# A change to a kernel

A Trainium2 kernel in raw Bass. Each change is traced through the code before it is run; then its result is given, and at the end why.

## The inputs

From the reference program:

~~~python
kernel_name = 'mk_metaformer_d2_conv_nchw384_2a48f6'
~~~

The reference program's inputs, by name, type and shape:

~~~text
x: float32 [8, 384, 32, 32]
L0_conv_in_proj_w: float32 [1536, 384]
L0_conv_conv_w: float32 [768, 3]
L0_conv_conv_b: float32 [768]
L0_conv_x_proj_w: float32 [56, 768]
L0_conv_dt_proj_w: float32 [768, 24]
L0_conv_dt_proj_b: float32 [768]
L0_conv_A_log: float32 [768, 16]
L0_conv_D: float32 [768]
L0_conv_out_proj_w: float32 [384, 768]
L0_ffn_W1: float32 [1536, 384]
L0_ffn_b1: float32 [1536]
L0_ffn_W2: float32 [384, 1536]
L0_ffn_b2: float32 [384]
L1_conv_offset: float32 [48, 2]
L1_ffn_W1: float32 [1536, 384]
L1_ffn_b1: float32 [1536]
L1_ffn_W2: float32 [384, 1536]
L1_ffn_b2: float32 [384]
~~~

## The kernel

This version passes the check below. Parts that the changes do not touch are left out, as marked.

~~~python
import concourse.bass as bass
from concourse import mybir
from contextlib import ExitStack
F32 = mybir.dt.float32
BF16 = mybir.dt.bfloat16
F32R = mybir.dt.float32r
ALU = mybir.AluOpType
ACT = mybir.ActivationFunctionType
AX = mybir.AxisListType
P = 128
B, DM, HW = 8, 384, 1024
CT = DM // P
DI = 2 * DM
KT = DI // P
NS = 16
DTR = (DM + 15) // 16
T = 512
NCHUNK = B * HW // T
STEPS = KT * NS
BC = 2 * NS
SLOTS = 12
BANKS = 4
BX, BY, BZ = 0, 1, 2
XROWS, XBC = 64, 32
GROUP = 4
POOL_N, POOL_LAG = (0, 1, 2, 4, 5, 7, 9, 10), 5
PE_N, TURN_N, SCALE_AHEAD, SCALED = (5, 7, 11, 13, 14, 15), (11, 13), 5, 2
SUM_AT = (4, 4, 8, 5, 10, 9, 10, 12, 11, 12, 15, 14, 13, 14, 15, 15)
COPY_Y, TURN_Y_AT, GATED_Y_AT = 5, (29, 38, 56, 73, 81, 1), (33, 42, 60, 76, 85, 2)
Y_IN = (BX, BZ, BY, BX, BX, BZ)
OUT_AT, OUT_PER = (0, 3, 11), (3, 3, 1)
OUT_IN, RES_AT = (BX, BY, BX), (13, 14, 22)
LAST_OUT_IN, EARLY_OUT_AT, LATE_OUT_AT = (BX, BY, BZ), (88, 82, 84), (89, 90, 91)
X_SUM_AT = 86
MEAN_AT, CENTER_AT, SQUARE_AT, VAR_AT, RSTD_AT, SCALE_AT = 18, 21, 25, 25, 31, 28
GATE_AT, GATE_IN = (20, 22, 37, 49, 62, 70), (BX, BZ, BY, BX, BY, BZ)
IN_AT, IN_IN = (28, 33, 34, 39, 45, 47), (BY, BZ, BX, BX, BY, BZ)
# ... lines 38 to 47 stand in the diff
TURN_B_AT, COPY_B_AT = 80, 90
DIAG_AT = (91, 94, 4, 9, 2, 7)
HALO_AT = 20
def later(c, first=0):
    return not isinstance(c, int) or c > first
def by_pool(c, q):
    k, n = q // NS, q % NS
    return len(POOL_N) * (KT * c + k) + len([m for m in POOL_N if m <= n])
def by_vector(c, q):
    k, n = q // NS, q % NS
    return (NS - len(POOL_N)) * (KT * c + k) + len([m for m in range(n + 1) if m not in POOL_N])
def by_drive(c, q):
    k, n = q // NS, q % NS
    return (NS - len(PE_N)) * (KT * c + k) + len([m for m in range(n + 1) if m not in PE_N])
def by_pe(c, q):
    k, n = q // NS, q % NS
    return len(PE_N) * (KT * c + k) + len([m for m in PE_N if m <= n])
def diag_n():
    return [n for n in PE_N if n not in TURN_N]
def diag_order():
    return sorted(range(len(diag_n())), key=lambda i: ((DIAG_AT[PE_N.index(diag_n()[i])] + NS) % STEPS, i))
def by_turn(c, q):
    k, n = q // NS, q % NS
    return len(TURN_N) * (KT * c + k) + TURN_N.index(n)
def by_sum(s, n):
    return s - n + sorted(range(NS), key=lambda m: (SUM_AT[m], m)).index(n) + 1
def out_at(m, k):
    return OUT_AT[m] + k // OUT_PER[m] + (m == 0 and k == KT - 1)
def b_row(n):
    return len([m for m in range(n) if m not in PE_N])
def b_rows(j):
    return [n for n in range(GROUP * j, GROUP * (j + 1)) if n not in PE_N]
class Lead:
    def __init__(self, nc, ctx):
        def sb(name, shape):
            return ctx.enter_context(nc.sbuf_tensor(f"{name}_lead", shape, F32))
        def sem(name):
            return ctx.enter_context(nc.semaphore(f"{name}_lead"))
        self.wsum, self.wmean = sb("wsum", [P, 2, GROUPS]), sb("wmean", [P, 2, GROUPS])
        self.one, self.eps = sb("one", [P, 1]), sb("eps", [P, 1])
# ... lines 88 to 92 left out
        at += CT * HW * 4
        self.w2 = nc.alloc_sbuf_tensor_at("w2", [P, MT, DM], F32R, offset=at)
        self.raw2 = nc.alloc_sbuf_tensor_at("raw2", [P, MT, DM], F32, offset=at)
        self.w1_in = [sem(f"w1_in{q}") for q in range(GROUPS)]
        self.x_first = [sem(f"x_first{h}") for h in range(HALVES)]
        self.w2_in, self.x_summed, self.x_stored = sem("w2_in"), sem("x_summed"), sem("x_stored")
        self.mean_full, self.centered, self.squared, self.var_full = (
            sem("mean_full"), sem("centered"), sem("squared"), sem("var_full"))
        self.ln_read, self.rstd_done, self.normed = sem("ln_read"), sem("rstd_done"), sem("normed")
        self.summed, self.sums_full, self.means_done, self.signed1 = (
            sem("summed"), sem("sums_full"), sem("means_done"), sem("signed1"))
def mixer(nc, x, x1, bc, in_wT, conv_w, conv_b, xp_wT, dt_wT, dt_b, A_log, D, out_wT, lead, W1T, W2T):
    with ExitStack() as ctx:
        def sb(name, shape, dt=F32):
            return ctx.enter_context(nc.sbuf_tensor(name, shape, dt))
        def bank(name):
            return ctx.enter_context(nc.psum_tensor(name, [P, T], F32))
        def sem(name):
            return ctx.enter_context(nc.semaphore(name))
        w_in = sb("w_in", [P, CT, 2 * DI])
        xn = sb("xn", [P, 2, CT, T])
        u = [sb("u0", [P, KT, T])]
        acc = sb("acc", [P, 3, T])
        xres = sb("xres", [P, CT, T])
        u.append(sb("u1", [P, KT, T]))
        w_out = sb("w_out", [P, KT, DM])
        w_x = sb("w_x", [P, KT, XROWS])
        w_dt = sb("w_dt", [DTR, DI])
        cw = sb("cw", [P, KT, 3])
        cb = sb("cb", [P, KT])
        dtb = sb("dtb", [P, KT])
        dskip = sb("dskip", [P, KT])
        aneg = sb("aneg", [P, KT, NS])
        ident = sb("ident", [P, P])
        mean_w = sb("mean_w", [P, 1])
        diag_d = sb("diag_d", [P, KT, P])
        eps_c = sb("eps_c", [P, 1])
        halo = sb("halo", [P, KT, 2])
        halo_mid = sb("halo_mid", [P, KT, 1])
# ... lines 132 to 138 stand in the diff
        b_t = sb("b_t", [P, 2, T // P, NS])
        diag_b = sb("diag_b", [P, len(diag_n()), T])
        dbu_t = sb("dbu_t", [P, SCALED, T])
        b_rep = sb("b_rep", [P, NS - len(PE_N), T])
        c_rep = sb("c_rep", [P, NS, T])
        slot = sb("slot", [P, SLOTS, T])
        carry = sb("carry", [P, STEPS])
        gate = sb("gate", [P, 2, T])
        yt = sb("yt", [P, T])
        state = ctx.enter_context(nc.psum_tensor("state", [P, BANKS, T], F32))
        ysum = bank("ysum")
        pg = [bank("px"), bank("py"), bank("pz")]
        px, py, pz = pg
# ... lines 152 to 158 stand in the diff
            sem("gap_set"), sem("consts"), sem("const_step"), sem("a_set"), sem("a_exp"), sem("diag_set"))
        halo_in, halo_step, halo_set = sem("halo_in"), sem("halo_step"), sem("halo_set")
        x_loaded = [sem("x_loaded0"), sem("x_loaded1")]
        xres_loaded, x_stored = sem("xres_loaded"), lead.x_stored
        mean_full, centered, squared, var_full = sem("mean_full"), sem("centered"), sem("squared"), sem("var_full")
        ln_done, rstd_done, normed = sem("ln_done"), sem("rstd_done"), sem("normed")
        in_full, in_read, conv_part, conv_done = sem("in_full"), sem("in_read"), sem("conv_part"), sem("conv_done")
        u_done = sem("u_done")
# ... lines 167 to 173 stand in the diff
        exp_done, scan_done, mult_done, pool_mult_done = sem("exp_done"), sem("scan_done"), sem("mult_done"), sem("pool_mult_done")
        red_done, carried = sem("red_done"), sem("carried")
        yt_copied, y_full, gated = sem("yt_copied"), sem("y_full"), sem("gated")
        z_full, z_read = sem("z_full"), sem("z_read")
        out_full, res_done = sem("out_full"), sem("res_done")
        block = ctx.enter_context(nc.Block())
        assert CT == 3
        XV = x.rearrange("b (t p) s -> b p t s", p=P)
        X1V = x1.rearrange("b (t p) s -> b p t s", p=P)
        @block.sync
        def _(sp):
            sp.dma_start(xn[:, 0], XV[0, :, :, 0:T]).then_inc(x_loaded[0], 16)
            sp.dma_start(w_in[:, :, 0:DI], in_wT.rearrange("(t p) n -> p t n", p=P)[:, :, 0:DI]).then_inc(in_w_in, 16)
            for o, i in ((cw, conv_w), (aneg, A_log)):
                sp.dma_start(o[:], i.rearrange("(t p) j -> p t j", p=P)).then_inc(params_in, 16)
            for o, i in ((cb, conv_b), (dtb, dt_b), (dskip, D)):
                sp.dma_start(o[:], i.rearrange("(t p) -> p t", p=P), allow_slow_non_contiguous=True).then_inc(params_in, 16)
            xw = xp_wT.rearrange("(t p) n -> p t n", p=P)
            sp.dma_start(w_x[:, :, XBC:], xw[:, :, DTR:]).then_inc(x_w_in, 16)
            sp.dma_start(w_x[:, :, 0:DTR], xw[:, :, 0:DTR]).then_inc(x_w_in, 16)
            sp.dma_start(w_dt[:], dt_wT).then_inc(dt_w_in, 16)
            sp.dma_start(xn[:, 1], XV[0, :, :, T:]).then_inc(x_loaded[1], 16)
            sp.dma_start(w_in[:, :, DI:], in_wT.rearrange("(t p) n -> p t n", p=P)[:, :, DI:]).then_inc(gate_w_in, 16)
            sp.dma_start(w_out[:], out_wT.rearrange("(t p) n -> p t n", p=P)).then_inc(out_w_in, 16)
            def load_x(image, c, h):
                sp.wait_ge(z_full, KT * (c + 1))
                sp.dma_start(xn[:, h], XV[image, :, :, h * T:(h + 1) * T]).then_inc(x_loaded[h], 16)
            def load_res(b, h):
                c = 2 * b + h
                if not isinstance(c, int) or c < NCHUNK - 1:
                    sp.wait_ge(var_full, c + 2)
                else:
                    sp.wait_ge(x_stored, 16 * c)
                nc.sync.sem_inc(res_free, 1)
                sp.dma_start(xres[:], XV[b, :, :, h * T:(h + 1) * T]).then_inc(xres_loaded, 16)
            def store(b, h):
                c = 2 * b + h
                sp.wait_ge(res_done, CT * (c + 1))
                sp.dma_start(X1V[b, :, :, h * T:(h + 1) * T], xres[:]).then_inc(x_stored, 16)
            def spread_b(d, h, j):
# ... lines 214 to 220 left out
                if later(d):
# ... lines 222 to 224 left out
            def spread_c(d, h, j):
                n = GROUP * j
                if later(d):
# ... lines 228 to 241 left out
            def chunk(b, h, before, after, more):
# ... lines 243 to 248 left out
                if after:
# ... lines 250 to 258 left out
            sp.wait_ge(z_full, KT * NCHUNK)
# ... lines 260 to 266 left out
            sp.wait_ge(out_full, CT * (NCHUNK - 1))
# ... lines 268 to 271 left out
        def _(pe):
            mm = nc.tensor.matmul
            mean = mean_w[:, 0:1].broadcast_to([P, P])
            def norm_mean(d, h, image):
                pe.wait_ge(x_loaded[h], 16 * (image + 1))
                if later(d, 1):
                    pe.wait_ge(res_done, CT * (d - 2) + 2)
                if isinstance(d, int) and d == 1:
                    pe.wait_ge(dt_read, 2)
# ... lines 281 to 288 left out
            def in_proj(d, h, m):
                if m == 0:
                    pe.wait_ge(normed, d + 1)
                if m == 1 and later(d):
                    pe.wait_ge(u_copied, KT * (d - 1) + 3)
                if m == 2 and later(d):
# ... lines 295 to 297 left out
                if m == 4:
                    if later(d):
# ... lines 300 to 302 left out
                if m == 5:
                    if later(d):
# ... lines 305 to 307 left out
                for t in range(CT):
                    last = mm(pg[IN_IN[m]][:], w_in[:, t, m * P:(m + 1) * P], xn[:, h, t], start=t == 0, stop=t == CT - 1)
# ... lines 310 to 316 left out
            def dt_proj(d, m):
                if m == 0:
                    pe.wait_ge(xp_read, d + 1)
                    if later(d):
                        pe.wait_ge(z_read, KT * (d - 1) + 4)
                if m == 1 and later(d):
                    pe.wait_ge(gated, KT * (d - 1) + 3)
                if m == 2 and later(d):
                    pe.wait_ge(u_copied, KT * (d - 1) + 5)
                if m == 3:
                    pe.wait_ge(dt_read, KT * d + 1)
                if m == 4:
                    if later(d):
# ... lines 330 to 334 left out
                mm(pg[DT_IN[m]][:], w_dt[:, m * P:(m + 1) * P], xp[0:DTR, :], start=True, stop=True).then_inc(dt_full, 1)
            def gate_proj(c, h, k):
                more = not isinstance(c, int) or c < NCHUNK - 1
                if k == 0:
                    if later(c):
                        pe.wait_ge(res_done, CT * c)
                    else:
                        pe.wait_ge(dt_read, EARLY)
                if k == 1:
                    pe.wait_ge(dt_read, KT * c + 6)
# ... lines 345 to 354 left out
                if k == 4:
                    if more:
                        pe.wait_ge(dt_read, KT * (c + 1) + 2)
                    else:
                        pe.wait_ge(gated, KT * c + 3)
                if k == 5:
                    if more:
                        pe.wait_ge(dt_read, KT * (c + 1) + 3)
                    else:
                        pe.wait_ge(u_copied, KT * c + 5)
                for t in range(CT):
                    last = mm(pg[GATE_IN[k]][:], w_in[:, t, DI + k * P:DI + (k + 1) * P], xn[:, h, t], start=t == 0, stop=t == CT - 1)
                last.then_inc(z_full, 1)
            def out_proj(c, h, m, ks, banks=OUT_IN):
                for k in ks:
# ... lines 370 to 380 left out
                    mm(pg[banks[m]][:], w_out[:, k, m * P:(m + 1) * P], u[h][:, k], start=k == 0, stop=False)
                    if k == KT - 1:
                        pe.wait_ge(xres_loaded, 16 * (c + 1))
                        mm(pg[banks[m]][:], ident[:], xres[:, m], start=False, stop=True).then_inc(out_full, 1)
            def sum_state(c, k, n):
                first, final = by_sum(n, n) == 1, by_sum(n, n) == NS
                if first and later(KT * c + k):
# ... lines 388 to 392 left out
                for j in range(T // P):
                    cols = slice(j * P, (j + 1) * P)
                    last = mm(ysum[:, cols], slot[:, (NS * k + n) % SLOTS, cols], ident[:], start=first and j == 0,
                              stop=final, is_transpose=True, skip_group_check=True)
                last.then_inc(red_done, 1)
            def bank_free(q):
                if q % NS in POOL_N:
                    pe.wait_ge(scan_done, STEPS * (NCHUNK - 1) + q + 1)
                else:
                    pe.wait_ge(mult_done, by_vector(NCHUNK - 1, q))
            def lead_mean(h):
                bank_free(STEPS - BANKS + h)
                pe.wait_ge(lead.x_summed, 2)
                mm(norm_bank[h], mean, xs[:, h], start=True, stop=True).then_inc(lead.mean_full, 1)
# ... lines 407 to 416 left out
            def turn_y(c, h, k):
                more = not isinstance(c, int) or c < NCHUNK - 1
                y = pg[Y_IN[k]] if more or k < KT - 1 else late_y
# ... lines 420 to 432 left out
                if k == 3:
                    if more:
                        pe.wait_ge(dt_read, KT * (c + 1) + 4)
# ... lines 436 to 451 left out
            def turn_u(c, k):
# ... lines 453 to 455 left out
                if k == 1:
                    pe.wait_ge(dt_read, KT * c + 5)
# ... lines 458 to 461 left out
                if k == 4:
                    if not isinstance(c, int) or c < NCHUNK - 1:
# ... lines 464 to 472 left out
            def turn_b(d):
                if later(d):
                    pe.wait_ge(u_copied, KT * d)
                else:
                    pe.wait_ge(dt_read, 3)
# ... lines 478 to 482 left out
            def drive(b, h, q):
# ... lines 484 to 493 left out
                elif later(STEPS * c + q, BANKS - 1):
# ... lines 495 to 506 left out
            def scan(b, h, before, after):
                c = 2 * b + h
                d = c + 1
                for q in range(STEPS):
                    if not after and q == STEPS - 1:
# ... lines 512 to 518 left out
                    if (q + BANKS) % NS in PE_N:
                        if q + BANKS < STEPS:
                            drive(b, h, q + BANKS)
                        elif after:
                            drive(b + h, 1 - h, q + BANKS - STEPS)
                    for k in range(KT):
                        if q == TURN_U_AT[k] and (after or k > 0):
                            turn_u(c if k > 0 else d, k)
                    if after and q == TURN_B_AT:
# ... lines 528 to 536 left out
                    for k in range(KT):
                        if q == DT_AT[k] and (after or k >= EARLY):
                            dt_proj(d if k < EARLY else c, k)
                        if q == GATE_AT[k]:
                            gate_proj(c, h, k)
                        if after and q == IN_AT[k]:
                            in_proj(d, 1 - h, k)
                    if after and q == MEAN_AT:
                        norm_mean(d, 1 - h, b + h)
                    if after and q == VAR_AT:
                        norm_var(d)
                    if after and q == XP_AT:
                        x_proj(d, 1 - h)
                    if not after:
# ... lines 551 to 567 left out
            for m in range(EARLY):
# ... lines 569 to 576 left out
            for i in range(0, NCHUNK // 2 - 1):
# ... lines 578 to 580 left out
            for n in sorted(range(NS), key=lambda m: (SUM_AT[m], m)):
                if SUM_AT[n] >= NS:
                    sum_state(NCHUNK - 1, KT - 1, n)
            lead_mean(1)
            turn_y(NCHUNK - 1, 1, KT - 1)
            lead_var(0)
            lead_var(1)
            out_proj(NCHUNK - 1, 1, 0, (KT - 1,), LAST_OUT_IN)
            out_proj(NCHUNK - 1, 1, 1, (KT - 1,), LAST_OUT_IN)
            lead_total()
            out_proj(NCHUNK - 1, 1, 2, (KT - 1,), LAST_OUT_IN)
        @block.scalar
        def _(act):
            af = nc.scalar.activation
            def norm_square(d, h):
                act.wait_ge(centered, d + 1)
                if later(d, 1):
                    act.wait_ge(x_stored, 16 * (d - 1))
                af(sq[:], xn[:, h], ACT.Square).then_inc(squared, 1)
            def norm_rstd(d):
                act.wait_ge(var_full, d + 1)
                af(py[:], py[:], ACT.Ln, bias=eps_c[:, 0:1]).then_inc(ln_done, 1)
                act.wait_ge(ln_done, d + 1)
                af(py[:], py[:], ACT.Exp, scale=-0.5).then_inc(rstd_done, 1)
            def conv_in(d, h, m, image):
                act.wait_ge(in_full, KT * d + m + 1)
                if later(KT * d + m, 2):
                    act.wait_ge(u_done, KT * d + m - 2)
                j = m % 3
                ps = pg[IN_IN[m]]
                if h == 0:
                    if m == 0 and later(d):
                        act.wait_ge(halo_set, image + 1)
                    af(halo[:, m], ps[:, T - 2:], ACT.Copy).then_inc(halo_in, 1)
                    af(acc[:, j], ps[:], ACT.Identity, bias=cb[:, m:m + 1], scale=cw[:, m, 2:3]).then_inc(in_read, 1)
                else:
                    if m == 0:
                        act.wait_ge(halo_set, image + 1)
                    for col in range(2):
                        af(acc[:, j, col:col + 1], ps[:, col:col + 1], ACT.Identity, bias=halo_bias[:, m, col:col + 1],
                           scale=cw[:, m, 2:3])
                    af(acc[:, j, 2:], ps[:, 2:], ACT.Identity, bias=cb[:, m:m + 1], scale=cw[:, m, 2:3]).then_inc(in_read, 1)
            def conv_silu(d, h, m):
                act.wait_ge(conv_done, KT * d + m + 1)
                if m == 0 and later(d, 1):
                    act.wait_ge(out_full, CT * (d - 1))
                af(u[h][:, m], acc[:, m % 3], ACT.Silu).then_inc(u_done, 1)
            def copy_xp(d):
                act.wait_ge(xp_full, d + 1)
                if later(d):
                    act.wait_ge(bc_stored, 16 * d)
                    act.wait_ge(dt_full, KT * d)
                    act.wait_ge(b_turned, d)
                af(xp[0:XROWS, :], pz[0:XROWS, :], ACT.Copy).then_inc(xp_read, 1)
            def store_bc(d, h):
                act.wait_ge(xp_read, d + 1)
# ... lines 637 to 653 stand in the diff
                    act.wait_ge(gated, KT * c + k - 1)
                af(gate[:, k % 2], pg[GATE_IN[k]][:], ACT.Silu).then_inc(z_read, 1)
            def decay(b, h, k, n):
                c = 2 * b + h
                q = NS * k + n
                s = STEPS * c + q
                if n == 0:
                    act.wait_ge(dt_done, KT * c + k + 1)
                if n in PE_N:
                    if later(s, SLOTS - 1):
                        act.wait_ge(red_done, by_sum(s - SLOTS, (n - SLOTS) % NS))
                    af(slot[:, q % SLOTS], dt[:, k], ACT.Exp, scale=aneg[:, k, n:n + 1]).then_inc(exp_done, 1)
                    return
                if (q < BANKS) == (h == 1):
                    act.wait_ge(carried, STEPS * (b + h) + q - BANKS + 1)
                elif later(s, BANKS - 1):
                    if (n - BANKS) % NS in POOL_N:
                        act.wait_ge(scan_done, s - BANKS + 1)
                    else:
                        act.wait_ge(mult_done, by_vector(c, q - BANKS) if q >= BANKS else by_vector(c - 1, q - BANKS + STEPS))
                af(state[:, (NS * k + n) % BANKS], dt[:, k], ACT.Exp, scale=aneg[:, k, n:n + 1]).then_inc(exp_done, 1)
            def keep_state(b, q):
                if q % NS in POOL_N:
                    act.wait_ge(scan_done, STEPS * 2 * b + q + 1)
                    last = slot[:, q % SLOTS, T - 1:T]
                else:
                    act.wait_ge(mult_done, by_vector(2 * b, q))
                    last = state[:, q % BANKS, T - 1:T]
                af(carry[:, q:q + 1], last, ACT.Copy).then_inc(carried, 1)
            def residual(c, m, banks=OUT_IN):
                act.wait_ge(out_full, CT * c + m + 1)
                af(xres[:, m], pg[banks[m]][:], ACT.Copy).then_inc(res_done, 1)
            def copy_u(c, k):
                act.wait_ge(u_turned, KT * c + k + 1)
                if later(KT * c + k):
                    act.wait_ge(scaled, len(TURN_N) * (KT * c + k))
                    act.wait_ge(pe_dbu_done, by_pe(c, NS * (k - 1) + diag_n()[-1]))
                af(dtu_t[:], pz[:], ACT.Copy).then_inc(u_copied, 1)
            def copy_b(d, h):
                act.wait_ge(b_turned, d + 1)
                if later(d, 1):
# ... lines 695 to 698 left out
            def set_diag(d, h, i):
                n = diag_n()[i]
                act.wait_ge(b_copied, d + 1)
                if later(d):
                    act.wait_ge(pe_dbu_done, by_pe(d - 1, STEPS - NS + n))
                for j in range(T // P):
                    last = af(diag_b[:, i, j * P:(j + 1) * P], ident[:], ACT.Copy, scale=b_t[:, h, j, n:n + 1])
                last.then_inc(diag_b_set, 1)
            def scale_u(c, h, q):
# ... lines 708 to 714 left out
                elif later(c):
                    act.wait_ge(pe_dbu_done, by_pe(c - 1, turns[at - SCALED]))
                for j in range(T // P):
                    cols = slice(j * P, (j + 1) * P)
                    last = af(dbu_t[:, at % SCALED, cols], dtu_t[:, cols], ACT.Copy, scale=b_t[:, h, j, n:n + 1])
                last.then_inc(scaled, 1)
            def lead_square(h):
                act.wait_ge(lead.centered, h + 1)
                act.wait_ge(mult_done, by_vector(NCHUNK - 1, STEPS - 1))
                act.wait_ge(pool_mult_done, by_pool(NCHUNK - 1, STEPS - 1))
                af(c_rep[:, CT * h:CT * (h + 1)], lead.xn[:, :, h * T:(h + 1) * T], ACT.Square).then_inc(lead.squared, 1)
            def lead_rstd(h):
                act.wait_ge(lead.var_full, h + 1)
                af(ln[:, h], norm_bank[h], ACT.Ln, bias=lead.eps[:, 0:1]).then_inc(lead.ln_read, 1)
                act.wait_ge(lead.ln_read, h + 1)
                af(norm_bank[h], ln[:, h], ACT.Exp, scale=-0.5).then_inc(lead.rstd_done, 1)
            def lead_sign(q):
                cols = slice(q * (HID // GROUPS), (q + 1) * (HID // GROUPS))
                act.wait_ge(lead.means_done, GROUPS)
                af(lead.w1[:, :, cols], lead.raw1[:, :, cols], ACT.Sign, bias=lead.wmean[:, 0, q:q + 1]).then_inc(lead.signed1, 1)
            def copy_y(c, k):
                act.wait_ge(red_done, STEPS * c + NS * (k + 1))
                if later(KT * c + k):
                    act.wait_ge(y_full, KT * c + k)
                af(yt[:], ysum[:], ACT.Copy).then_inc(yt_copied, 1)
            def scan(b, h, before, after):
                c = 2 * b + h
                d = c + 1
                for q in range(STEPS):
                    if h == 0 and q >= BANKS:
                        keep_state(b, q - BANKS)
                    if h == 1 and q < BANKS:
                        keep_state(b, STEPS - BANKS + q)
                    decay(b, h, q // NS, q % NS)
                    if q % NS == COPY_Y:
                        if q >= NS:
                            copy_y(c, q // NS - 1)
                        elif before:
                            copy_y(c - 1, KT - 1)
                    for m in range(CT):
                        if before and q == RES_AT[m]:
                            residual(c - 1, m)
                    for k in range(KT):
                        if q == COPY_U_AT[k] and (after or k > 0):
                            copy_u(c if k > 0 else d, k)
                    if (q + SCALE_AHEAD) % NS in TURN_N:
                        scale_u(c, h, q + SCALE_AHEAD)
                    if after and q == COPY_B_AT:
                        copy_b(d, 1 - h)
                    for i in range(len(diag_n())):
                        if q == DIAG_AT[PE_N.index(diag_n()[i])]:
                            if q < NS:
                                if before:
                                    set_diag(c, h, i)
                            elif after:
                                set_diag(d, 1 - h, i)
                    if after and q == SQUARE_AT:
                        norm_square(d, 1 - h)
                    if after and q == RSTD_AT:
                        norm_rstd(d)
# ... lines 775 to 781 stand in the diff
                    for g in range(len(SILU_AT)):
                        if q == SILU_AT[g]:
                            if after:
                                for m in SILU_CONV[g]:
# ... lines 786 to 791 stand in the diff
                        store_bc(d, 1 - h)
            act.wait_ge(consts, 1)
            norm_square(0, 0)
            nc.scalar.preload_act_table_set("natural_log_exp_and_others")
            norm_rstd(0)
            act.wait_ge(params_in, 16 * 5)
            af(aneg[:], aneg[:], ACT.Exp).then_inc(a_exp, 1)
            act.wait_ge(a_set, 1)
            for g in range(0, KT, 3):
                for m in range(g, g + 3):
# ... lines 802 to 813 stand in the diff
            copy_u(0, 0)
            scan(0, 0, False, True)
            for i in range(0, NCHUNK // 2 - 1):
                scan(i, 1, True, True)
                scan(i + 1, 0, True, True)
            scan(B - 1, 1, True, False)
            copy_y(NCHUNK - 1, KT - 1)
            lead_square(0)
            lead_square(1)
            lead_rstd(0)
            lead_rstd(1)
            for m in range(CT):
                residual(NCHUNK - 1, m, LAST_OUT_IN)
            lead_sign(0)
        @block.gpsimd
        def _(pool):
            tt = nc.gpsimd.tensor_tensor
            nc.gpsimd.memset(ident[:], 0.0).then_inc(const_step, 1)
            nc.gpsimd.memset(eps_c[:], 1e-6)
            nc.gpsimd.memset(mean_w[:], 1.0 / DM)
            nc.gpsimd.memset(lead.one[:], 1.0)
            nc.gpsimd.memset(lead.eps[:], 1e-5)
            pool.wait_ge(const_step, 1)
            nc.gpsimd.affine_select(out=ident[:], in_=ident[:], compare_op=ALU.not_equal, fill=1.0, base=0,
# ... lines 838 to 846 stand in the diff
                if later(KT * c + k, 1):
                    pool.wait_ge(u_turned, KT * c + k - 1)
                    pool.wait_ge(dbu_done, (NS - len(PE_N)) * (KT * c + k - 1))
                tt(dtu[:, k % 2], dt[:, k], u[h][:, k], ALU.mult).then_inc(dtu_done, 1)
            def drive(c, k, n):
                q = NS * k + n
                s = STEPS * c + q
                if n == 0:
                    pool.wait_ge(dtu_done, KT * c + k + 1)
                if k == 0 and n == b_rows(n // GROUP)[0]:
                    pool.wait_ge(b_in[n // GROUP], 16 * (c + 1))
                if later(s, SLOTS - 1):
                    pool.wait_ge(red_done, by_sum(s - SLOTS, (n - SLOTS) % NS))
                tt(slot[:, q % SLOTS], dtu[:, k % 2], b_rep[:, b_row(n)], ALU.mult).then_inc(dbu_done, 1)
            def pool_times_c(b, h, q):
                c = 2 * b + h
                n = q % NS
                pool.wait_ge(scan_done, STEPS * c + q + 1)
                if q < NS:
                    pool.wait_ge(c_in[n // GROUP], 16 * (c + 1))
                if h == 0:
                    pool.wait_ge(carried, STEPS * b + q + 1)
                tt(slot[:, q % SLOTS], slot[:, q % SLOTS], c_rep[:, n], ALU.mult).then_inc(pool_mult_done, 1)
# ... lines 870 to 876 stand in the diff
                tt(xs, xs, lead.xn[:, 2].rearrange(by_half, h=2), ALU.add).then_inc(lead.x_summed, 1)
            def halo_terms(image):
                pool.wait_ge(halo_in, KT * (image + 1))
                tt(halo_bias[:], cw[:, :, 0:1].broadcast_to([P, KT, 2]), halo[:], ALU.mult)
                tt(halo_mid[:], cw[:, :, 1:2], halo[:, :, 1:2], ALU.mult).then_inc(halo_step, 1)
                pool.wait_ge(halo_step, 2 * image + 1)
                tt(halo_bias[:, :, 0:1], halo_bias[:, :, 0:1], halo_mid[:], ALU.add).then_inc(halo_step, 1)
                pool.wait_ge(halo_step, 2 * image + 2)
                tt(halo_bias[:], halo_bias[:], cb[:].unsqueeze(2).broadcast_to([P, KT, 2]), ALU.add).then_inc(halo_set, 1)
            def scan(b, h, before, after):
                c = 2 * b + h
                for q in range(STEPS):
                    if q % NS not in PE_N:
                        drive(c, q // NS, q % NS)
                    if q >= POOL_LAG and (q - POOL_LAG) % NS in POOL_N:
                        pool_times_c(b, h, q - POOL_LAG)
                    if before and q < POOL_LAG and (q - POOL_LAG) % NS in POOL_N:
# ... lines 894 to 902 stand in the diff
                        if q // NS + 1 < KT:
# ... lines 904 to 911 stand in the diff
                scan(i, 1, True, True)
                scan(i + 1, 0, True, True)
            scan(B - 1, 1, True, False)
            for q in range(STEPS - POOL_LAG, STEPS):
                if q % NS in POOL_N:
                    pool_times_c(B - 1, 1, q)
        @block.vector
        def _(dve):
            v = nc.vector
            def norm_center(d, h, image):
                dve.wait_ge(mean_full, d + 1)
                dve.wait_ge(x_loaded[h], 16 * (image + 1))
                v.tensor_tensor(xn[:, h], xn[:, h], py[:].unsqueeze(1).broadcast_to([P, CT, T]), ALU.subtract).then_inc(centered, 1)
            def norm_scale(d, h):
                dve.wait_ge(rstd_done, d + 1)
                v.tensor_tensor(xn[:, h], xn[:, h], py[:].unsqueeze(1).broadcast_to([P, CT, T]), ALU.mult).then_inc(normed, 1)
            def conv(d, m):
                a, ps = acc[:, m % 3], pg[IN_IN[m]]
                dve.wait_ge(in_read, KT * d + m + 1)
                v.scalar_tensor_tensor(a[:, 1:], ps[:, 0:T - 1], cw[:, m, 1:2], a[:, 1:], ALU.mult, ALU.add).then_inc(conv_part, 1)
                dve.wait_ge(conv_part, KT * d + m + 1)
                v.scalar_tensor_tensor(a[:, 2:], ps[:, 0:T - 2], cw[:, m, 0:1], a[:, 2:], ALU.mult, ALU.add).then_inc(conv_done, 1)
            def recur(b, h, k, n):
                c = 2 * b + h
                q = NS * k + n
                s = STEPS * c + q
                dve.wait_ge(exp_done, s + 1)
                if n in PE_N:
                    dve.wait_ge(pe_dbu_done, by_pe(c, q))
                else:
                    dve.wait_ge(dbu_done, by_drive(c, q))
                if h == 1 and q == 0:
                    dve.wait_ge(carried, STEPS * (b + 1) - BANKS)
                if h == 1 and q == STEPS - BANKS:
                    dve.wait_ge(carried, STEPS * (b + 1))
                to = slot[:, q % SLOTS] if n in POOL_N else state[:, q % BANKS]
                decay, drive = state[:, q % BANKS], slot[:, q % SLOTS]
                if n in PE_N:
                    decay, drive = drive, decay
                v.tensor_tensor_scan(to, decay, drive, carry[:, q:q + 1] if h else 0.0,
                                     ALU.mult, ALU.add).then_inc(scan_done, 1)
# ... lines 953 to 958 left out
            def gated_y(c, h, k):
                dve.wait_ge(y_full, KT * c + k + 1)
                dve.wait_ge(z_read, KT * c + k + 1)
                y = late_y if isinstance(c, int) and KT * c + k == KT * NCHUNK - 1 else pg[Y_IN[k]][:]
# ... lines 963 to 972 left out
            def lead_sum(q):
                dve.wait_ge(lead.w1_in[q], 16)
                cols = slice(q * (HID // GROUPS), (q + 1) * (HID // GROUPS))
                v.tensor_reduce(lead.wsum[:, 0, q:q + 1], lead.raw1[:, :, cols], AX.XY, ALU.add).then_inc(lead.summed, 1)
# ... lines 977 to 980 left out
            def scan(b, h, before, after):
# ... lines 982 to 984 left out
                for q in range(STEPS):
# ... lines 986 to 989 left out
                    if after and q == CENTER_AT:
                        norm_center(d, 1 - h, b + h)
                    if after and q == SCALE_AT:
                        norm_scale(d, 1 - h)
                    for k in range(KT):
                        if after and q == CONV_AT[k]:
# ... lines 996 to 1013 left out
            for i in range(0, NCHUNK // 2 - 1):
# ... lines 1015 to 1019 left out
            gated_y(NCHUNK - 1, 1, KT - 1)
# ... lines 1021 to 1028 left out
FFN_B = GROUPS * (B // GROUPS)
# ... lines 1030 to 1040 left out
SIDE = 32
# ... lines 1042 to 1044 left out
NMAT = 2 * CT * PPG
# ... lines 1046 to 1054 left out
def layers(nc, x, out, tops, lead, offset, W1T, b1, W2T, b2):
    assert B // GROUPS == 1 and CT == 3 and MT == 12 and AHEAD == 4
    with ExitStack() as ctx:
# ... lines 1058 to 1068 left out
        def sb(name, shape, dt=F32):
            return ctx.enter_context(nc.sbuf_tensor(f"{name}_l", shape, dt))
        def sem(name):
            return ctx.enter_context(nc.semaphore(f"{name}_l"))
# ... lines 1073 to 1102 left out
        lag, whole, part, scale = sb("lag", [P, SIDE]), sb("whole", [P, NMAT]), sb("part", [P, NMAT]), sb("scale", [P, NMAT])
# ... lines 1104 to 1151 left out
        def _(sp):
# ... lines 1153 to 1175 left out
            def load_d(d):
# ... lines 1177 to 1186 left out
                if d < B and MOVED[d] == B - 1:
                    sp.wait_ge(lead.x_stored, 16 * NCHUNK)
# ... lines 1189 to 1415 left out
        def _(act):
# ... lines 1417 to 1425 left out
            def norm_rstd(f):
                n = ln_index(f)
                nc.scalar.preload_act_table_set("natural_log_exp_and_others")
                for h in range(HALVES):
# ... lines 1430 to 1434 left out
                    af(rstd[:, half(h)], ph[h][:], ACT.Ln, bias=eps_t[:, 0:1]).then_inc(ln_read, 1)
                for h in range(HALVES):
                    act.wait_ge(ln_read, HALVES * n + h + 1)
                    r = rstd[:, half(h)]
                    af(r, r, ACT.Exp, scale=-0.5).then_inc(rstd_done, 1)
# ... lines 1440 to 1449 left out
            def up_bias(f, m, h):
# ... lines 1451 to 1454 left out
                af(hid[:, m, half(h)], ph[h][:], ACT.Identity, bias=bias1[:, f // FFN_B, m:m + 1]).then_inc(up_read, 1)
# ... lines 1456 to 1458 left out
            def gelu(f, k):
# ... lines 1460 to 1467 left out
                af(g[:, k % 2], hid[:, k], ACT.Gelu, scale=gain[0][:]).then_inc(gelu_done, 1)
            def down_bias(f, m):
                if m == 0:
                    act.wait_ge(down_full, MT * (f + 1))
                    if f == 0:
                        act.wait_ge(lead.x_stored, 16 * NCHUNK)
# ... lines 1474 to 1477 left out
                for h in range(HALVES):
                    af(y2[:, m, half(h)], acc[HALVES * m + h][:], ACT.Identity,
                       bias=bias2[:, f // FFN_B, m:m + 1]).then_inc(down_read, 1)
            def image(f, before, more, more2):
# ... lines 1482 to 1522 left out
                else:
# ... lines 1524 to 1526 left out
                    for k in range(3, MT):
# ... lines 1528 to 1531 left out
                        if f == LAST[0] and k == 9:
                            nc.scalar.preload_act_table_set("natural_log_exp_and_others")
                            act.wait_ge(tapped, 2)
                            af(blocks[:], blocks[:], ACT.Exp, scale=-2.0).then_inc(gauss, 1)
# ... lines 1536 to 1538 left out
            def sign1(layer, q):
                act.wait_ge(means_done, q + 1 if layer == 0 else GROUPS + 3)
                af(w1[:, :, group(HID, q)], raw1[:, :, group(HID, q)], ACT.Sign, bias=wmean[:, 0, q:q + 1]).then_inc(signed1, 1)
            def sign2(layer, q):
                act.wait_ge(means_done, GROUPS + 1 if layer == 0 else GROUPS + 3)
                af(w2[:, :, group(DM, q)], raw2[:, :, group(DM, q)], ACT.Sign, bias=wmean[:, 1, q:q + 1]).then_inc(signed2, 1)
# ... lines 1545 to 1560 left out
            def rstd_of_d(d):
                for h in range(HALVES):
# ... lines 1563 to 1567 left out
                    af(rstd[:, half(h)], ph[h][:], ACT.Ln, bias=(eps_c if d < B else eps_t)[:, 0:1]).then_inc(ln_read_d, 1)
                for h in range(HALVES):
                    act.wait_ge(ln_read_d, HALVES * d + h + 1)
                    af(ph[h][:], rstd[:, half(h)], ACT.Exp, scale=-0.5).then_inc(rstd_d, 1)
# ... lines 1572 to 1591 left out
            for m in range(MT):
# ... lines 1593 to 1603 left out
                if m == VAR_BEFORE:
                    norm_rstd(1)
                    act.wait_ge(tapped, 1)
                    af(tap[:], tap[:], ACT.Exp, scale=-2.0).then_inc(gauss, 1)
# ... lines 1608 to 1610 left out
            nc.scalar.preload_act_table_set("natural_log_exp_and_others")
# ... lines 1612 to 1638 left out
        def _(dve):
# ... lines 1640 to 1677 left out
            def top_across(f, j, count):
# ... lines 1679 to 1681 left out
                v.tensor_scalar(gain[j][:], ph[1][:, 0:1], Q_EPS, 1.0 / Q_BOUND, ALU.add, ALU.mult).then_inc(top_eps[j], 1)
# ... lines 1683 to 1690 left out
            def result_gain(f):
# ... lines 1692 to 1694 left out
                v.tensor_scalar(gain[1][:], gain[1][:], Q_EPS, 1.0 / Q_BOUND, ALU.add, ALU.mult).then_inc(top_eps[1], 1)
# ... lines 1696 to 1699 left out
            def add_residual(f, m):
                dve.wait_ge(quant, CT * f + m + 1)
                dve.wait_ge(xres_loaded, 16 * (f + 1))
                v.scalar_tensor_tensor(y2[:, m], y2[:, m], -Q_CLIP, xres[:, m], ALU.max, ALU.add).then_inc(added, 1)
# ... lines 1704 to 1773 left out
            def group_sum1(layer, q):
                dve.wait_ge(w1_in[q], 16 * (layer + 1))
                return v.tensor_reduce(wsum[:, 0, q:q + 1], raw1[:, :, group(HID, q)], AX.XY, ALU.add)
            def group_sum2(layer, q):
                dve.wait_ge(w2_in, 16 * (layer + 1))
                return v.tensor_reduce(wsum[:, 1, q:q + 1], raw2[:, :, group(DM, q)], AX.XY, ALU.add)
# ... lines 1780 to 1783 left out
            def taps():
# ... lines 1785 to 1792 left out
                then(v.tensor_scalar(whole[:], off[:], MAGIC, None, ALU.add))
                then(v.tensor_scalar(whole[:], whole[:], MAGIC, None, ALU.subtract))
                then(v.tensor_tensor(part[:], off[:], whole[:], ALU.subtract))
                for j in range(5):
                    then(v.tensor_scalar(tap[:, j], part[:], float(j - 2), None, ALU.add))
                v.tensor_tensor(tap[:], tap[:], tap[:], ALU.mult).then_inc(tapped, 1)
            def taps_sum():
                then(v.tensor_scalar(tmp[:, 0], whole[:], lag[:, 0:1], None, ALU.add))
# ... lines 1801 to 1803 left out
                then(v.tensor_tensor(tmp[:, 3], tap[:, 0], tap[:, 1], ALU.add))
                for j in range(2, 5):
                    then(v.tensor_tensor(tmp[:, 3], tmp[:, 3], tap[:, j], ALU.add))
                then(v.reciprocal(tmp[:, 3], tmp[:, 3]))
                then(v.tensor_tensor(scale[:], tmp[:, 2], tmp[:, 3], ALU.mult))
                assert chain[0] == SETUP_STEPS
            def blocks_part():
                dve.wait_ge(up_full, UPS)
                then(v.tensor_tensor(work[:], over_j(lag[:]), over_o(whole[:]), ALU.add))
                then(v.tensor_tensor(blocks[:], work[:], over_o(part[:]), ALU.add))
                v.tensor_tensor(blocks[:], blocks[:], blocks[:], ALU.mult).then_inc(tapped, 1)
                then(v.tensor_tensor(work[:], work[:], work[:], ALU.mult))
            def blocks_rest():
# ... lines 1817 to 1820 left out
                then(v.tensor_tensor(blocks[:], blocks[:], over_o(scale[:]), ALU.mult))
# ... lines 1822 to 1921 left out
        def _(pool):
            tt = nc.gpsimd.tensor_tensor
# ... lines 1924 to 1937 left out
            def sum_tiles(f):
# ... lines 1939 to 1945 left out
                tt(o[:], xn[:, 0], xn[:, 1], ALU.add).then_inc(x_summed, 1)
                pool.wait_ge(x_summed, 2 * n - 1)
                tt(o[:], o[:], xn[:, 2], ALU.add).then_inc(x_summed, 1)
            def sum_tiles_d(d):
# ... lines 1950 to 1957 left out
                tt(o[:], a[:, 0], a[:, 1], ALU.add).then_inc(x_summed_d, 1)
                pool.wait_ge(x_summed_d, 2 * d + 1)
                tt(o[:], o[:], a[:, 2], ALU.add).then_inc(x_summed_d, 1)
            def sum_squares(f):
                pool.wait_ge(squared, HALVES * (ln_index(f) + 1))
                tt(sq[:, :, 0], sq[:, :, 0], sq[:, :, 1], ALU.add).then_inc(sq_summed, 1)
                pool.wait_ge(sq_summed, 2 * sq_index(f) - 1)
                tt(sq[:, :, 0], sq[:, :, 0], sq[:, :, 2], ALU.add).then_inc(sq_summed, 1)
            def add_moved(d):
# ... lines 1967 to 1971 left out
                for t in range(CT):
                    pool.wait_ge(te_done, CT * d + t + 1)
                    tt(res[:, t].rearrange("p (y x) -> p y x", x=SIDE), te[:, t].rearrange("p (x y) -> p y x", y=SIDE),
                       xres[:, t].rearrange("p (y x) -> p y x", x=SIDE), ALU.add).then_inc(added_d, 1)
# ... lines 1976 to 2025 left out
~~~

## The check

Each version is built for the chip and then run in the instruction-level simulator with its race detector on. The run must end, and the outputs must be finite and agree with the reference within bounds. A version can fail by a data race, a semaphore race, a deadlock, NaN or inf, wrong values, a read of memory that it has not written, or a refusal by the build. The simulator fills memory that was never written with NaN and refuses most reads of bytes that still belong to an earlier tile.

## Change 1, to the kernel above

~~~diff
--- before.py
+++ after.py
@@ -38,10 +38,10 @@
 CONV_IN_AT, CONV_AT = (33, 38, 41, 46, 50, 54), (31, 37, 40, 45, 50, 51)
 SILU_AT = (31, 45, 57, 80)
 SILU_CONV, SILU_GATE = ((), (0, 1, 2), (3, 4, 5), ()), ((0, 1), (2,), (3,), (4, 5))
+SOFT = ((4, 6), (), (), (0, 4))
 XP_AT, XP_COPY_AT = 53, 60
 DT_AT, DT_IN = (57, 59, 63, 65, 2, 18), (BX, BY, BZ, BX, BZ, BZ)
 DT_READ_AT = (63, 65, 73, 77, 9, 23)
-DT_ADD_AT = (67, 72, 77, 92, 30, 38)
 EARLY = 4
 DT_U_AT = 4
 TURN_U_AT, COPY_U_AT = (84, 13, 29, 44, 60, 75), (95, 20, 36, 48, 68, 84)
@@ -132,7 +132,6 @@
         halo_bias = sb("halo_bias", [P, KT, 2])
         sq = xres
         xp = sb("xp", [P, T])
-        rl = sb("rl", [P, EARLY, T])
         dt = sb("dt", [P, KT, T])
         dtu = sb("dtu", [P, 2, T])
         dtu_t = sb("dtu_t", [P, T])
@@ -152,7 +151,7 @@
         late_y = state[:, (STEPS - 2) % BANKS]
         norm_bank = [state[:, (STEPS - BANKS + h) % BANKS] for h in range(2)]
         total_bank = state[:, (STEPS - 1) % BANKS]
-        xs, ln = rl[:, 0:2], rl[:, 2:4]
+        xs, ln = dt[:, 0:2], dt[:, 2:4]
         in_w_in, params_in, x_w_in, dt_w_in = sem("in_w_in"), sem("params_in"), sem("x_w_in"), sem("dt_w_in")
         out_w_in, gate_w_in = sem("out_w_in"), sem("gate_w_in")
         gap_set, consts, const_step, a_set, a_exp, diag_set = (
@@ -167,7 +166,7 @@
         xp_full, xp_read, bc_stored = sem("xp_full"), sem("xp_read"), sem("bc_stored")
         b_in, c_in = ([sem(f"{name}{j}") for j in range(NS // GROUP)] for name in ("b_in", "c_in"))
         bc_seen, res_free, c_free = sem("bc_seen"), sem("res_free"), sem("c_free")
-        dt_full, dt_read, sp_exp, sp_done, dt_done = sem("dt_full"), sem("dt_read"), sem("sp_exp"), sem("sp_done"), sem("dt_done")
+        dt_full, dt_read, dt_done = sem("dt_full"), sem("dt_read"), sem("dt_done")
         dtu_done, dbu_done, pe_dbu_done = sem("dtu_done"), sem("dbu_done"), sem("pe_dbu_done")
         u_turned, u_copied, b_turned, b_copied, diag_b_set, scaled = (
             sem("u_turned"), sem("u_copied"), sem("b_turned"), sem("b_copied"), sem("diag_b_set"), sem("scaled"))
@@ -637,17 +636,10 @@
                 act.dma_start(bc[h], xp[XBC:XROWS, :]).then_inc(bc_stored, 16)
             def dt_read_tile(d, m):
                 act.wait_ge(dt_full, KT * d + m + 1)
-                if m < 2 and later(d):
-                    act.wait_ge(dt_done, KT * d + m - 1)
-                if m >= EARLY:
-                    act.wait_ge(dt_done, KT * d + m - EARLY + 1)
-                af(dt[:, m], pg[DT_IN[m]][:], ACT.Abs, bias=dtb[:, m:m + 1])
-                af(rl[:, m % EARLY], pg[DT_IN[m]][:], ACT.Relu, bias=dtb[:, m:m + 1]).then_inc(dt_read, 1)
-            def softplus(d, m):
-                act.wait_ge(dt_read, KT * d + m + 1)
-                af(dt[:, m], dt[:, m], ACT.Exp, scale=-1.0).then_inc(sp_exp, 1)
-                act.wait_ge(sp_exp, KT * d + m + 1)
-                af(dt[:, m], dt[:, m], ACT.Ln, bias=1.0).then_inc(sp_done, 1)
+                af(dt[:, m], pg[DT_IN[m]][:], ACT.Identity, bias=dtb[:, m:m + 1]).then_inc(dt_read, 1)
+            def softplus(d, first, end):
+                act.wait_ge(dt_read, KT * d + end)
+                af(dt[:, first:end], dt[:, first:end], ACT.Softplus).then_inc(dt_done, end - first)
             def gate_silu(c, k):
                 act.wait_ge(z_full, KT * c + k + 1)
                 if later(KT * c + k, 1):
@@ -775,7 +767,6 @@
                     for k in range(KT):
                         if q == DT_READ_AT[k] and (after or k >= EARLY):
                             dt_read_tile(d if k < EARLY else c, k)
-                            softplus(d if k < EARLY else c, k)
                     for k in range(KT):
                         if after and q == CONV_IN_AT[k]:
                             conv_in(d, 1 - h, k, b)
@@ -786,6 +777,8 @@
                                     conv_silu(d, 1 - h, m)
                             for k in SILU_GATE[g]:
                                 gate_silu(c, k)
+                            if SOFT[g] and (after or SOFT[g][0] >= EARLY):
+                                softplus(d if SOFT[g][0] < EARLY else c, *SOFT[g])
                             nc.scalar.preload_act_table_set("natural_log_exp_and_others")
                     if after and q == XP_COPY_AT:
                         copy_xp(d)
@@ -802,12 +795,12 @@
                     conv_in(0, 0, m, 0)
                 for m in range(g, g + 3):
                     conv_silu(0, 0, m)
-            nc.scalar.preload_act_table_set("natural_log_exp_and_others")
             copy_xp(0)
             store_bc(0, 0)
             for m in range(EARLY):
                 dt_read_tile(0, m)
-                softplus(0, m)
+            softplus(0, 0, EARLY)
+            nc.scalar.preload_act_table_set("natural_log_exp_and_others")
             copy_b(0, 0)
             for i in diag_order():
                 set_diag(0, 0, i)
@@ -838,9 +831,6 @@
                                     pattern=[[-1, P]], channel_multiplier=1).then_inc(const_step, 1)
             pool.wait_ge(const_step, 2)
             nc.gpsimd.sem_inc(consts, 1)
-            def dt_add(d, m):
-                pool.wait_ge(sp_done, KT * d + m + 1)
-                tt(dt[:, m], dt[:, m], rl[:, m % EARLY], ALU.add).then_inc(dt_done, 1)
             def dt_u(c, h, k):
                 pool.wait_ge(dt_done, KT * c + k + 1)
                 pool.wait_ge(u_done, KT * (c + 1))
@@ -870,7 +860,7 @@
             def sum_x():
                 pool.wait_ge(lead.x_first[0], 16)
                 pool.wait_ge(lead.x_first[1], 16)
-                pool.wait_ge(dt_done, KT * NCHUNK)
+                pool.wait_ge(exp_done, STEPS * (NCHUNK - 1) + 2 * NS)
                 by_half = "p (h s) -> p h s"
                 tt(xs, lead.xn[:, 0].rearrange(by_half, h=2), lead.xn[:, 1].rearrange(by_half, h=2), ALU.add).then_inc(lead.x_summed, 1)
                 pool.wait_ge(lead.x_summed, 1)
@@ -894,9 +884,6 @@
                         pool_times_c(b if h else b - 1, 1 - h, q - POOL_LAG + STEPS)
                     if h == 0 and q == HALO_AT:
                         halo_terms(b)
-                    for k in range(KT):
-                        if q == DT_ADD_AT[k] and (after or k >= EARLY):
-                            dt_add(c + 1 if k < EARLY else c, k)
                     if not after and q == X_SUM_AT:
                         sum_x()
                     if q % NS == DT_U_AT:
@@ -904,8 +891,6 @@
                             dt_u(c, h, q // NS + 1)
                         elif after:
                             dt_u(c + 1, 1 - h, 0)
-            for m in range(EARLY):
-                dt_add(0, m)
             dt_u(0, 0, 0)
             scan(0, 0, False, True)
             for i in range(0, NCHUNK // 2 - 1):
~~~

### Trace

1. Hunks in order.
 - Constants: `SOFT` is added, one range per `SILU_AT` entry, and `DT_ADD_AT` goes.
 - SBUF: `rl` ([P, 4, T] F32, 8192 bytes per partition) goes.
 - Aliases: `xs, ln` move from `rl` to `dt[:, 0:2]` and `dt[:, 2:4]`.
 - Semaphores: `sp_exp` and `sp_done` go.
 - ScalarE helpers: `dt_read_tile` becomes one Identity with bias, and its two waits on `dt_done` go. `softplus` becomes one Softplus over `dt[:, first:end]` that adds `end - first` to `dt_done`.
 - ScalarE scan: `softplus` moves from beside `dt_read_tile` to after the SiLU group.
 - ScalarE start: one Softplus over four tiles, with the table preload after it.
 - GpSimd: `dt_add` and its calls go; `sum_x` waits on `exp_done` instead of `dt_done`.

2. The range table first. `SILU_AT = (31, 45, 57, 80)`, so `SOFT[0] = (4, 6)` runs at q=31 and `SOFT[3] = (0, 4)` at q=80. Groups 1 and 2 hold `()`, and `SOFT[g] and (...)` stops before `SOFT[g][0]`, so there is no index error. With `after` true, q=31 serves chunk c and q=80 serves d. In the last chunk `4 >= EARLY` keeps the q=31 call, and the q=80 call is skipped, as there is no next chunk.

3. Is each tile read into `dt` before its Softplus? `DT_READ_AT = (63, 65, 73, 77, 9, 23)`. Tiles 0 to 3 of d arrive by q=77, before q=80; tiles 4 and 5 of c arrive at q=9 and 23, before q=31. The wait is `act.wait_ge(dt_read, KT * d + end)`. For d=1, end=4 it is 10: six from chunk 0 plus four. For c=0, end=6 it is 6. Each Identity increments on completion, so the read after write on the engine is ordered by a semaphore.

4. Do the counts on `dt_done` still mean the same tile? Start: `softplus(0, 0, EARLY)` brings 4. Chunk 0, q=31: 6. Chunk 0, q=80: 10. Chunk 1, q=31: 12. At the end: 8 for each of the image pairs does not apply; the total is 6 per chunk, 96 for 16 chunks. Waits ask for `KT * c + k + 1`: for c=1, k=3 that is 10, met by the Softplus that covers tiles 0 to 3; for k=4 it is 11, met at 12. Only ScalarE increments, in order, so no different increment can meet a wait early.

5. Is an increment of 4 or 2 legal on a compute instruction? The Trainium skill's overview gives 16 for a DMA and 1 for compute. The Bass description says a compute semaphore can increment by 1, which does not state a cap. Neither text shows a build refusal, so this stays a residual risk.

6. Can the later position hang something? `decay` with k=4 waits at q=64, after q=31 on the same queue. k=0 of d starts after q=80. GpSimd `dt_u` for k+1 stands at q = 16k+4: k=4 at q=52, k=5 at q=68, and tile 0 of d at q=84, which wants the q=80 Softplus. ScalarE at q=80 needs earlier state banks (s-4) and slots (s-12), both behind GpSimd's q=84. The SiLU group at q=31 needs `z_full` of gates 0 and 1; `gate_proj` k=1 waits for `dt_read` 6c+6, which ScalarE gives at q=23. No cycle in the printed lines.

7. Removed waits: `if m < 2 and later(d)` and `if m >= EARLY` guarded reuse of `rl[:, m % EARLY]`. That buffer is gone. Does anything else need them, such as GpSimd's read of `dt[:, m]` in `dt_u`? The write of tile 0 for d comes at q=63. By then `decay` has waited for scans of about q=58. Those scans waited for `dbu_done` or `pe_dbu_done` of k=3, and GpSimd's `drive` for k=3 waited for `dtu_done` of k=3, hence of k=0. Tile 3 is written at q=77, after scans of k=4 have been awaited. Tile 4 is written at q=9 of the next chunk and tile 5 at q=23, where scans of the new chunk's early steps have been awaited. That closes the write after read.

8. ScalarE's own readers of `dt`: decays of k=0 to 3 are issued at q up to 63. At q=63 the decay (k=3) precedes `dt_read_tile` of tile 0, a different tile; tile 3 waits until q=77. Tile 5's last reader is q=95, its next write q=23. The Trainium skill makes ScalarE a strict FIFO, but issue order alone is not completion. `exp_done` of those old decays was consumed by VectorE scans whose `scan_done` ScalarE has since awaited, so the order holds through semaphores too.

9. PSUM side: formerly Abs and Relu both read `pg[DT_IN[m]]` and the second one incremented `dt_read`. Now the one Identity reads it and increments. Every TensorE wait on `dt_read` keeps its meaning and its position.

10. `xs` on `dt[:, 0:2]`: `sum_x` runs at q=86 of the last chunk. Readers there are decays of k=0 and 1, q up to 31; `pool.wait_ge(exp_done, STEPS * (NCHUNK - 1) + 2 * NS)` is 96·15+32 = 1472, exactly their completion. GpSimd's own `dt_u` reads were followed by `dtu_done` waits in `drive`. No later Softplus touches tiles 0 or 1, since the q=80 call is skipped. First reader `lead_mean` waits for `lead.x_summed`.

11. `ln` on `dt[:, 2:4]`: `lead_rstd` writes it after the final scan and after `lead.var_full`. Decays of k=2 and 3 and `dt_u` of 2 and 3 lie far behind that chain. Shapes stay [P, 2, T] in F32.

12. Does losing 8 KiB move anything under the lead's fixed-address tensors? `w_in`, `xn`, `u0`, `acc` come before `rl` and take 18432 + 12288 + 12288 + 6144 = 49152 bytes, so they do not move. The lines that set the lead's base are left out; nothing printed ties it to a tensor after `rl`.

13. Softplus itself: log(1 + exp(x)) equals relu(x) + log(1 + exp(-|x|)), so the value agrees. The operand [P, 4, T] has 2048 elements per partition, legal in SBUF. Table: the Trainium skill's ScalarE page lists functions with an open end and does not name Softplus. It says that the compiler back end places a load before each activation that needs one, so a set mismatch is normally repaired. At the start Identity and Copy need no special set, being fillers. Whether the builder and the simulator accept this function cannot be settled from the code.

14. Removed names: `sp_exp`, `sp_done`, `rl` and `DT_ADD_AT` have no printed use left; some lines are left out.

15. Weighing: ordering, counts and reuse all close. The riskiest new access is the GpSimd write of `xs` over `dt`, closed by the `exp_done` wait of 1472. What remains is a refusal over Softplus or over the increment of 4, possible but not shown. The forecast is a pass.

Verdict before the run: it passes the check (chance of passing: 66 in 100).

### Result

The version passed the check.

## Why change 1 passed

A near version failed with a data race:

~~~text
RaceCondition: Single-core race (core 0)
WRITE(u0) without proper synchronization with prior op WRITE(raw2_53) that updates w2_in_lead to 16, but this WRITE only waited on w2_in_lead >= 0. The prior op is SDMA packets on HWDGE queue of SP (qSPDynamicHW) engines 0,1,2,3,4,5,6,7,8,9,10,11,12,13,14,15 (#193 on engine 0).
Prior Instruction I-586 :  SP DMACopy wait:S[out_full]>=45 out=[dt.float32@raw2_53_set:[[4608, 128], [384, 12], [1, 380]]] in=[dt.float32@in_W2T_0_set:[[384, 128], [49152, 12], [1, 380]]] queue=qSPDynamicHW mode=Copy oob_is_err=True cce_op=AluOpType.bypass single_packet=False ant_dge_precooked=True  update:S[w2_in_lead]+=16
[cut]
~~~

From that version to this one:

~~~diff
--- before.py
+++ after.py
@@ -152,5 +152,5 @@
         norm_bank = [state[:, (STEPS - BANKS + h) % BANKS] for h in range(2)]
         total_bank = state[:, (STEPS - 1) % BANKS]
-        xs, ln = u[0][:, 0:2], u[0][:, 2:4]
+        xs, ln = dt[:, 0:2], dt[:, 2:4]
         in_w_in, params_in, x_w_in, dt_w_in = sem("in_w_in"), sem("params_in"), sem("x_w_in"), sem("dt_w_in")
         out_w_in, gate_w_in = sem("out_w_in"), sem("gate_w_in")
@@ -861,5 +861,5 @@
                 pool.wait_ge(lead.x_first[0], 16)
                 pool.wait_ge(lead.x_first[1], 16)
-                pool.wait_ge(out_full, CT * (NCHUNK - 1))
+                pool.wait_ge(exp_done, STEPS * (NCHUNK - 1) + 2 * NS)
                 by_half = "p (h s) -> p h s"
                 tt(xs, lead.xn[:, 0].rearrange(by_half, h=2), lead.xn[:, 1].rearrange(by_half, h=2), ALU.add).then_inc(lead.x_summed, 1)
~~~

The place most likely to break is the new home of `xs`, because the lead loads weights at fixed addresses over mixer buffers that are no longer needed. In the near version `xs` lay in `u[0]`, and `sum_x` waited for `out_full` at `CT * (NCHUNK - 1)` = 45. The message shows SP's DMA into `raw2_53` waiting on the same `out_full` >= 45, and a `WRITE(u0)` that had waited on `w2_in_lead` only to 0. So the weight DMA and the writer of `u0` both started once the old `u0` was free, with nothing between them. The message does not print the later instruction; it is likely the first `tt(xs, ...)` of `sum_x`.

`xs, ln = dt[:, 0:2], dt[:, 2:4]` moves the pair off those bytes. `raw2` takes 12 × 384 × 4 = 18432 bytes, the size of `u0` plus `acc`, and `dt` is declared well after both; the start offset is on left-out lines.

Old readers of `dt[:, 0:2]` are ScalarE's decays of k=0 and 1, all counted by `exp_done` at 96 × 15 + 32 = 1472, and GpSimd's own `dt_u`, whose `dtu_done` its `drive` has awaited. The Softplus at q=80 is skipped in the last chunk. The deciding rule, from the message, is that a wait freeing the old data does not order two new writers of the same bytes.

On a chip. No chip run of this version is shown, and a pass in the simulator leaves that open.

The trace in hindsight. The forecast was right. Step 10 decided it: it closed the old readers of `dt[:, 0:2]` with the 1472 count. It did not ask whether a lead DMA also writes those bytes, which is what broke the near version; step 12 came close, adding 49152 bytes up to the end of `acc`, but rested on left-out lines for the base.

Step 7 is false in "`decay` has waited for scans of about q=58": q=61 to 63 are in `PE_N` and wait on `red_done`, so the last state wait in `decay` is at q=60, for q=56. That is still k=3, so its close stands. Step 10 is false in calling `lead_mean` the first reader of `xs`: the second `tt` of `sum_x` reads it first, after its own wait on `lead.x_summed` at 1, so the order holds.

The pass settles, for this build and the simulator, the doubts of steps 5 and 13 over an increment of 4 and over `ACT.Softplus`.

To carry over. When scratch moves onto a buffer thought to be dead, check both its old readers and any other new writer of the same bytes, such as a fixed-address DMA released by the same wait.
